# A change to a kernel

A Trainium2 kernel in Tile for eight cores. Each change is traced through the code before it is run; then its result is given, and at the end why.

## The inputs

From the reference program:

~~~python
kernel_name = 'mk_seq_preln_d1_jaxref_r8_93c2b7'
_drawn_inputs = setup_float32
def setup_float32(seed: int=0):
    np.random.seed(seed)
    _w = jnp.asarray
    def _L0_attn_setup():
        import jax, jax.numpy as jnp
        import numpy as np
        B, T, D = (2, 256, 128)
        H, DH = (16, 64)
        BASE = 10000.0
        def _rotate_half(u):
            u1, u2 = (u[..., :u.shape[-1] // 2], u[..., u.shape[-1] // 2:])
            return jnp.concatenate((-u2, u1), axis=-1)
        def _rope_cos_sin(seq_len, dim, dtype):
            inv_freq = 1.0 / BASE ** (jnp.arange(0, dim, 2, dtype=jnp.float32) / dim)
            t = jnp.arange(seq_len, dtype=jnp.float32)
            freqs = jnp.einsum('i,j->ij', t, inv_freq)
            emb = jnp.concatenate((freqs, freqs), axis=-1)
            return (emb.astype(dtype), jnp.cos(emb).astype(dtype), jnp.sin(emb).astype(dtype))
        key = jax.random.key(0)
        k1, k2, k3 = jax.random.split(key, 3)
        x = jax.random.normal(k1, (B, T, D), dtype=jnp.float32)
        qkv_w = jax.random.normal(k2, (3 * H * DH, D), dtype=jnp.float32) * np.sqrt(2.0 / (3 * H * DH))
        out_w = jax.random.normal(k3, (D, H * DH), dtype=jnp.float32) * np.sqrt(2.0 / D)
        return {'x': x, 'qkv_w': qkv_w, 'out_w': out_w}
    _L0_attn_in = _L0_attn_setup()
    def _L0_ffn_setup():
        import jax, jax.numpy as jnp
        import numpy as np
        CAPACITY_FACTOR = 1.25
        key = jax.random.key(0)
        ks = jax.random.split(key, 6)
        B, S, H, E = (4, 512, 128, 8)
        scale = 1.0 / np.sqrt(H)
        return {'tokens': jax.random.normal(ks[0], (B, S, H), dtype=jnp.float32), 'gate_w': jax.random.normal(ks[1], (E, H), dtype=jnp.float32) * scale, 'w1': jax.random.normal(ks[2], (E, H, H), dtype=jnp.float32) * scale, 'b1': jax.random.normal(ks[3], (E, H), dtype=jnp.float32) * 0.01, 'w2': jax.random.normal(ks[4], (E, H, H), dtype=jnp.float32) * scale, 'b2': jax.random.normal(ks[5], (E, H), dtype=jnp.float32) * 0.01}
    _L0_ffn_in = _L0_ffn_setup()
    _d = {'L0_attn_x': _L0_attn_in['x'], 'L0_attn_qkv_w': _L0_attn_in['qkv_w'], 'L0_attn_out_w': _L0_attn_in['out_w'], 'L0_ffn_gate_w': _L0_ffn_in['gate_w'], 'L0_ffn_w1': _L0_ffn_in['w1'], 'L0_ffn_b1': _L0_ffn_in['b1'], 'L0_ffn_w2': _L0_ffn_in['w2'], 'L0_ffn_b2': _L0_ffn_in['b2']}
    _x0 = _d['L0_attn_x']
    _d['L0_attn_x'] = jax.random.normal(jax.random.fold_in(jax.random.key(0), 1), (2, 1024, 128), dtype=_x0.dtype)
    del _x0
    return _d
def setup_float32(seed=0):
    import zlib
    import numpy as np
    out = dict(_drawn_inputs(seed))
    spreads = {}
    factors = {}
    for name, (base, spread) in spreads.items():
        noise = np.random.default_rng([zlib.crc32(name.encode()), seed]).standard_normal(out[name].shape)
        drawn = base * np.exp(spread * noise) if base else spread * noise
        out[name] = jnp.asarray(drawn.astype(out[name].dtype))
    for name, factor in factors.items():
        out[name] = (out[name] * factor).astype(out[name].dtype)
    return out
def setup_inputs():
    return {k: jnp.asarray(v).astype(jnp.bfloat16) for k, v in setup_float32(0).items()}
~~~

## The kernel

This version passes the check below. Parts that the changes do not touch are left out, as marked.

~~~python
import numpy as np
import ml_dtypes
import concourse.bass as bass
import concourse.tile as tile
from concourse import mybir
BF = mybir.dt.bfloat16
F32 = mybir.dt.float32
I32 = mybir.dt.int32
ALU = mybir.AluOpType
ACTF = mybir.ActivationFunctionType
AX = mybir.AxisListType
P = 128
T = 1024
CH = 512
# ... lines 15 to 21 stand in the diff
CHUNKS = [(0, 512, 128), (512, 384, 96), (896, 128, 0)]
def input_shard_spec():
    return {
        "L0_attn_x": ("core_a", None, None),
        "L0_attn_out_w": (None, ("core_b", "hbm")),
    }
def _rope_tables():
    dh = 64
    inv = 1.0 / 10000.0 ** (np.arange(0, dh, 2, dtype=np.float32) / dh)
    f = np.outer(np.arange(T, dtype=np.float32), inv).astype(np.float32)
    e = np.concatenate([f, f], axis=1)
    cos, sin = np.cos(e).T, np.sin(e).T
    sin = np.concatenate([-sin[:32], sin[32:]], axis=0)
    cos = np.concatenate([cos, cos], axis=0)
    sin = np.concatenate([sin, sin], axis=0)
    out = np.zeros((NCH, P, 2, CH), np.float32)
    for c in range(NCH):
        out[c, :, 0] = cos[:, c * CH:(c + 1) * CH]
        out[c, :, 1] = sin[:, c * CH:(c + 1) * CH]
    return out.astype(ml_dtypes.bfloat16)
def kernel(tc, ins, outs):
    nc = tc.nc
    x_d = ins["L0_attn_x"]
    w_d = ins["L0_attn_qkv_w"]
    ow_d = ins["L0_attn_out_w"]
# ... lines 47 to 56 stand in the diff
            return pp.tile([P, 2, CH] if dt == F32 else [P, 2048], dt, name=name, tag="S", bufs=2)
        def mid(name, dt=F32):
            return pp.tile([P, CH] if dt == F32 else [P, 1024], dt, name=name, tag="M", bufs=2)
        xr = cp.tile([P, 8, P], BF, name="xr")
        cs = cp.tile([P, NCH, 2, CH], BF, name="cs")
        ow = cp.tile([P, 256], BF, name="ow")
        gw = cp.tile([8, P], BF, name="gw")
        for h in range(2):
            nc.sync.dma_start(out=xr[:, 2 * h:2 * h + 2], in_=x_d[0, 256 * h:256 * h + 256].rearrange("(t p) d -> p t d", p=P))
# ... lines 66 to 81 stand in the diff
            nc.sync.dma_start(out=t[:], in_=x_d[0, q0:q0 + n].rearrange("(g p) d -> g p d", p=m)[bass.ds(hg_y, 1)].rearrange("g p d -> p (g d)"))
            xo.append(t)
        nc.scalar.preload_act_table_set("natural_log_exp_and_others")
        idb = cp.tile([P, P], BF, name="idb")
        nc.gpsimd.memset(idb[:], 1.0)
        nc.gpsimd.affine_select(out=idb[:], in_=idb[:], pattern=[[1, P]], compare_op=ALU.is_equal, fill=0.0, base=0, channel_multiplier=-1)
        wz = cp.tile([P, CH], BF, name="wz")
# ... lines 89 to 93 left out
        nc.gpsimd.affine_select(out=idr[:].rearrange("p (g u c) -> p g u c", u=2, c=16), in_=idr[:].rearrange("p (g u c) -> p g u c", u=2, c=16),
                                pattern=[[32, 4], [-16, 2], [1, 16]], compare_op=ALU.is_equal, fill=0.0, base=16, channel_multiplier=-1)
        cen = cp.tile([P, P], BF, name="cen")
        nc.gpsimd.memset(cen[:], -1.0 / P)
        nc.gpsimd.affine_select(out=cen[:], in_=cen[:], pattern=[[1, P]], compare_op=ALU.not_equal, fill=1.0 - 1.0 / P, base=0, channel_multiplier=-1)
        msk = cp.tile([P, P], BF, name="msk")
        nc.gpsimd.memset(msk[:], 0.0)
        nc.gpsimd.affine_select(out=msk[:], in_=msk[:], pattern=[[1, P]], compare_op=ALU.is_ge, fill=-1.0e30, base=0, channel_multiplier=-1)
        wrm = big("wrm")
        for i in range(7):
            nc.tensor.matmul(wrm[:, 0], wz[:, 0:P], wz[:], start=True, stop=True)
        qz = [[cp.tile([P, 2, CH], BF, name=f"qz{p}{c}") for c in range(NCH)] for p in range(2)]
        for c in range(NCH):
            for p in range(2):
                e = nc.vector if c == 0 else nc.gpsimd
                e.memset(qz[p][c][64:128, 0, :].bitcast(F32), 0.0)
                e.memset(qz[p][c][0:64, 1, :].bitcast(F32), 0.0)
        kt = [[cp.tile([P, CH], BF, name=f"kt{p}{c}") for c in range(NCH)] for p in range(2)]
        va = [cp.tile([P, 4, 4, 65], BF, name=f"va{c}") for c in range(NCH)]
# ... lines 113 to 143 stand in the diff
        def bound3(ps):
# ... lines 145 to 154 stand in the diff
            for i in range(2):
                nc.tensor.transpose(wps[:, i * P:(i + 1) * P], wt[:, 2, i * P:(i + 1) * P], idb[:])
            nc.scalar.copy(wT[:, 2].rearrange("d (p h) -> d h p", h=2), wps[:, 0:256].rearrange("d (h p) -> d h p", h=2))
        xT = [cp.tile([P, CH], BF, name=f"xT{c}") for c in range(NCH)]
        st = [wp.tile([P, 4, 6], F32, name=f"st{c}") for c in range(NCH)]
        mv = [wp.tile([P, 4, 2], F32, name=f"mv{c}") for c in range(NCH)]
        rs = [wp.tile([P, 4], F32, name=f"rs{c}") for c in range(NCH)]
        xl = [wp.tile([P, 4, P], BF, name=f"xl{c}") for c in range(NCH)]
        def bn(c, ii):
            for i in ii:
                nc.vector.bn_stats(st[c][:, i], xr[:, 4 * c + i])
# ... lines 166 to 168 left out
        def rstd(c):
            nc.scalar.activation(rs[c][:], mv[c][:, :, 1], ACTF.Ln, bias=epst[:])
            nc.scalar.activation(rs[c][:], rs[c][:], ACTF.Exp, scale=-0.5)
        def norm(c):
            for i in range(4):
                e = nc.vector if c == 0 else nc.gpsimd
                e.tensor_scalar(xl[c][:, i], xr[:, 4 * c + i], mv[c][:, i, 0:1], rs[c][:, i:i + 1], ALU.subtract, ALU.mult)
        def xtrans(c):
            tp = mid(f"tp{c}", BF)
            for i in range(4):
                nc.tensor.transpose(tp[:, i * P:(i + 1) * P], xl[c][:, i], idb[:])
            if c == 0:
                nc.vector.tensor_copy(xT[c][:], tp[:, 0:CH])
            else:
                nc.vector.tensor_scalar(xT[c][:], tp[:, 0:CH], fsc[:], None, ALU.mult)
        def proj(c, p, s):
            m = wp.tile([P, 2, CH], BF, name=f"m{c}{p}{s}", tag="m", bufs=4)
            raw = c == 0 and s == 0
            if c == 0:
                ps = big(f"pj{c}{p}{s}")
                parts = [ps[:, 0], ps[:, 1]]
            else:
                parts = [mid(f"pj{c}{p}{s}{u}")[:] for u in range(2)]
            for u, w in enumerate((wT, wR)):
                nc.tensor.matmul(parts[u], w[:, s, p * P:(p + 1) * P], xT[c][:], start=True, stop=True)
            if raw:
                src = wp.tile([P, 2, CH], BF, name=f"raw{c}{p}", tag="raw", bufs=2)
                nc.scalar.mul(src[:], ps[:], fsc[:])
            def rest(e=nc.vector):
                if c == 0:
                    nc.vector.tensor_tensor(m[:], (src if raw else ps)[:], cs[:, c], ALU.mult)
                else:
                    for u in range(2):
                        nc.vector.tensor_tensor(m[:, u], parts[u], cs[:, c, u], ALU.mult)
                if s == 1:
                    e.tensor_tensor(kt[p][c][:], m[:, 0], m[:, 1], ALU.add)
                else:
                    nc.vector.tensor_tensor(qz[p][c][0:64, 0], m[0:64, 0], m[0:64, 1], ALU.add)
                    e.tensor_tensor(qz[p][c][64:128, 1], m[64:128, 0], m[64:128, 1], ALU.add)
            return rest
        def vproj(c):
            nc.gpsimd.memset(va[c][:, :, :, 64:65], 1.0)
            o = va[c][:, :, :, 0:64]
            evac = nc.scalar.copy if c == 0 else nc.vector.tensor_copy
            rest = []
            for b in range(2):
                ps = pp.tile([P, 2, 256], F32, name=f"pv{c}{b}", tag="M", bufs=2)
                for i in range(2):
                    nc.tensor.matmul(ps[:, i], xT[c][:, (2 * b + i) * P:(2 * b + i + 1) * P], wT[:, 2], start=True, stop=True)
                rest.append(lambda b=b, ps=ps: evac(o[:, 2 * b:2 * b + 2], ps[:].rearrange("p i (h d) -> p i h d", h=4)))
            return rest
        OT = [[cp.tile([P, n], BF, name=f"OT{p}{k}") for k, (q0, n, m) in enumerate(CHUNKS)] for p in range(2)]
        class Attend:
            def __init__(self, k, heads):
                self.k, self.heads = k, heads
                q0, n, _ = CHUNKS[k]
                self.n, self.nt, self.t0 = n, n // P, q0 // P
                self.c, self.off = q0 // CH, q0 % CH
                nh = self.nh = len(heads)
                self.tg = f"{k}{heads[0]}"
                self.per = 1 if nh * self.nt * 65 <= 512 else nh
                self.hb = nh // self.per
# ... lines 231 to 248 stand in the diff
                                             qz[h // 2][c][:, a, off + i0 * P:off + n], start=True, stop=not (self.pmask and j >= t0), skip_group_check=True)
                            if self.pmask and j >= t0:
# ... lines 251 to 284 stand in the diff
                for b, acc in enumerate(self.accs):
                    rc = rcs[:, k, (heads[0] + b * hb) * nt:(heads[0] + (b + 1) * hb) * nt].rearrange("p (h i) -> p h i", i=nt).unsqueeze(3)
                    nc.vector.reciprocal(rc, acc[:, :, :, 64:65])
# ... lines 288 to 300 stand in the diff
                    p = heads[2 * pr] // 2
                    tp = mid(f"ot{tg}{pr}", BF)
                    for i in range(nt):
                        nc.tensor.transpose(tp[:, i * P:(i + 1) * P], o[:, i, 2 * pr:2 * pr + 2].rearrange("p h d -> p (h d)"), idb[:])
                    if k == 2 and pr == 1:
                        nc.scalar.copy(OT[p][k][:], tp[:, 0:n])
                    else:
                        nc.vector.tensor_copy(OT[p][k][:], tp[:, 0:n])
        every = []
        def exchange(dst, src, **pat):
            sem = cc.sems[every.index(dst)]
            inc = cc.remote_dma_broadcast_einops(dst[:], src, remote_sem=sem, **pat)
            cc.wait_inc(sem, inc, acquire=[dst[:]])
        SW = [72, 72, 80]
        snd = [cp.tile([m or P, 8 if m else 1, w], F32, name=f"snd{k}") for k, ((q0, n, m), w) in enumerate(zip(CHUNKS, SW))]
        rx = [cp.tile([m or P, 8, w], F32, name=f"rx{k}") for k, ((q0, n, m), w) in enumerate(zip(CHUNKS, SW))]
        xg = cp.tile([P, 2, 8], F32, name="xg")
        xgl = cp.tile([P, 2, 8], F32, name="xgl")
        def outproj(k):
            q0, n, m = CHUNKS[k]
            m_ = m or P
            ps = [pp.tile([P, 2, 136], F32, name=f"op{k}{b}", tag="M", bufs=2) for b in range(2 if m else 1)]
            for i in range(4 if m else 1):
                o = ps[i // 2][0:m_, i % 2]
                for p in range(2):
                    lt = OT[p][k][:, i * m_:(i + 1) * m_]
                    nc.tensor.matmul(o[:, :], lt, oT[:, p, 0:136], start=(p == 0), stop=False, skip_group_check=True)
# ... lines 328 to 343 stand in the diff
        x1 = [cp.tile([m, 68], F32, name=f"x1{k}") for k, (q0, n, m) in enumerate(CHUNKS[:2])]
        allx = [cp.tile([m, 8, 68], F32, name=f"allx{k}") for k, (q0, n, m) in enumerate(CHUNKS[:2])]
        lgs = [cp.tile([m, 8], F32, name=f"lg{k}") for k, (q0, n, m) in enumerate(CHUNKS[:2])]
        def top2(dst, lg, tg, m):
            m8 = wp.tile([m, 8], F32, name=f"m8{tg}")
            nc.vector.max(m8[:], lg)
            nc.vector.tensor_scalar(dst, lg, m8[:, 1:2], None, ALU.is_ge)
        def finish_gate(k):
            q0, n, m = CHUNKS[k]
            lg = lgs[k]
            nc.vector.tensor_reduce(lg[:], rx[k][:, bass.ds(hv, 4), 64:72].rearrange("p r e -> p e r"), axis=AX.X, op=ALU.add)
            nc.vector.tensor_tensor(lg[:], lg[:], xg[0:m, k], ALU.add)
            top2(x1[k][:, 64:68].bitcast(BF), lg[:], k, m)
        def finish(k):
# ... lines 358 to 365 stand in the diff
                nc.sync.dma_start(out=out[b, q0:q0 + n].rearrange("(g p) d -> p g d", p=m), in_=allx[k][:, 4 * b:4 * b + 4, 0:64].bitcast(BF))
        xl1 = cp.tile([P, 2, P], BF, name="xl1")
        ohl = cp.tile([P, 2, 8], BF, name="ohl")
        lgl = cp.tile([P, 2, 8], F32, name="lgl")
        tot = cp.tile([1, 8], F32, name="tot")
        def last_chunk(xl1, ohl, lgl):
            xp = mid("xpl")
            for b in range(2):
                nc.tensor.matmul(xp[:, b * P:(b + 1) * P], idb[:], xlast[:, 4 * b], start=True, stop=False)
                for r in range(4):
                    nc.tensor.matmul(xp[:, b * P:(b + 1) * P], idb[:], rx[2][:, 4 * b + r, 0:64].bitcast(BF), start=False, stop=(r == 3))
            nc.scalar.copy(xl1[:], xp[:, 0:256].rearrange("p (b d) -> p b d", b=2))
            nc.sync.dma_start(out=out[:, 896:1024].rearrange("b p d -> p b d"), in_=xl1[:])
            nc.vector.tensor_reduce(lgl[:], rx[2][:, :, 64:72].rearrange("p (b r) e -> p b e r", r=4), axis=AX.X, op=ALU.add)
            nc.vector.tensor_tensor(lgl[:], lgl[:], xgl[:], ALU.add)
            for b in range(2):
                top2(ohl[:, b], lgl[:, b], f"l{b}", P)
        def count(tot):
            cps = pp.tile([1, 64], F32, name="cps", tag="acc", bufs=2)
            nc.tensor.matmul(cps[:], ones[0:CHUNKS[0][2], 0:1], allx[0][:, :, 64:68].bitcast(BF), start=True, stop=False, skip_group_check=True)
            nc.tensor.matmul(cps[:, 0:32], ones[:, 1:2], rx[2][:, :, 72:74].bitcast(BF), start=False, stop=False, skip_group_check=True)
            nc.tensor.matmul(cps[:, 0:16], ones[:, 0:1], ohl[:].rearrange("p b e -> p (b e)"), start=False, stop=False, skip_group_check=True)
            nc.tensor.matmul(cps[:], ones[0:CHUNKS[1][2], 0:1], allx[1][:, :, 64:68].bitcast(BF), start=False, stop=True, skip_group_check=True)
            nc.vector.tensor_reduce(tot[:], cps[:].rearrange("p (r e) -> p e r", e=8), axis=AX.X, op=ALU.add)
        gT = cp.tile([P, 2, 8], BF, name="gT")
        oT = cp.tile([P, 2, 144], BF, name="oT")
        xlast = cp.tile([P, 8, P], BF, name="xlast")
        gt0 = cp.tile([P, 8], BF, name="gt0")
        xoT = cp.tile([P, 224], BF, name="xoT")
        xlT = cp.tile([P, 256], BF, name="xlT")
# ... lines 396 to 403 stand in the diff
            for i in range(2):
                nc.tensor.transpose(ps[:, i * P:(i + 1) * P], ow[:, i * P:(i + 1) * P], idb[:])
            nc.vector.tensor_copy(gt0[:], ps[:, 512:520])
            nc.vector.tensor_copy(oT[:, :, 0:128], ps[:, 0:256].rearrange("p (a b) -> p a b", b=P))
        def hilo(dst_hi, dst_lo, ps):
            nc.vector.tensor_copy(dst_hi, ps)
            nc.vector.tensor_tensor(dst_lo, ps, dst_hi, ALU.subtract)
        def gate2():
            ps = mid("g2")
            nc.tensor.matmul(ps[:, 0:8], cen[:], gt0[:], start=True, stop=True)
            hilo(gT[:, 0], gT[:, 1], ps[:, 0:8])
        def gate3():
            ps = mid("g3")
            for p in range(2):
                for i in range(2):
                    nc.tensor.matmul(ps[:, p * 8:p * 8 + 8], ow[:, p * P:(p + 1) * P], gT[:, i], start=(i == 0), stop=(i == 1))
            v = ps[:, 0:16].rearrange("p (a b) -> p a b", b=8)
            hilo(oT[:, :, 128:136], oT[:, :, 136:144], v)
        def xo1():
            ps = mid("xo1", BF)
            for k in range(2):
                m = CHUNKS[k][2]
                nc.tensor.transpose(ps[:, k * P:k * P + m], xo[k][:], idb[0:m, 0:m])
            nc.vector.tensor_copy(xoT[:], ps[:, 0:224])
        def xo2():
            ps = mid("xo2")
            for k in range(2):
                m = CHUNKS[k][2]
                for i in range(2):
                    nc.tensor.matmul(ps[0:m, k * 8:k * 8 + 8], xoT[:, k * P:k * P + m], gT[:, i], start=(i == 0), stop=(i == 1))
            for k in range(2):
                m = CHUNKS[k][2]
                nc.vector.tensor_copy(xg[0:m, k], ps[0:m, k * 8:k * 8 + 8])
        def xl1_():
            ps = mid("xl1p", BF)
            for b in range(2):
                nc.tensor.transpose(ps[:, b * P:(b + 1) * P], xlast[:, 4 * b], idb[:])
            nc.vector.tensor_copy(xlT[:], ps[:, 0:256])
        def xl2_():
            ps = mid("xl2p")
            for b in range(2):
                for i in range(2):
                    nc.tensor.matmul(ps[:, b * 8:b * 8 + 8], xlT[:, b * P:(b + 1) * P], gT[:, i], start=(i == 0), stop=(i == 1))
            nc.vector.tensor_copy(xgl[:], ps[:, 0:16].rearrange("p (a b) -> p a b", b=8))
        A = {(k, h): Attend(k, [h, h + 1]) for k in (0, 1) for h in (0, 2)}
        A[2] = Attend(2, [0, 1, 2, 3])
        G = [g for a in A.values() for g in a.steps()]
        n_ = 0
        fins = {}
        for a in A.values():
            n_ += len(a.steps())
            fins[n_ - 1] = a
        def S(*gs):
            for g in gs:
                G[g][0].step(G[g][1])
        def V(*gs):
            for g in gs:
                G[g][0].av(G[g][1])
                if g in fins:
                    fins[g].fin()
        every += rx + allx + [xlast]
# ... lines 465 to 571 stand in the diff
            count(tot)
        tmn = wp.tile([1, 2], F32, name="tmn")
        nc.vector.tensor_reduce(tmn[:, 0:1], tot[:], axis=AX.X, op=ALU.min)
        nc.vector.tensor_scalar(tmn[:, 1:2], tmn[:, 0:1], CAP + 0.5, None, ALU.is_lt)
        redo = cp.tile([1, 1], I32, name="redo")
        nc.vector.scalar_tensor_tensor(redo[:], tmn[:, 0:1], -1.0e5, tmn[:, 1:2], ALU.is_lt, ALU.add)
        rv = nc.values_load(redo[0:1, 0:1], min_val=0, max_val=2)
        with tc.If(rv > 0, preferred_fallthrough_block=False):
            with tc.If(rv > 1):
                with tc.sbuf_pool(name="slowa", bufs=1) as sp:
# ... lines 582 to 584 left out
                    nc.vector.reciprocal(ivs[:], fsc[:])
                    nc.vector.tensor_scalar(isc[:], ivs[:], 0.125, None, ALU.mult)
                    for p in range(2):
                        nc.vector.tensor_scalar(kt[p][1][:], kt[p][1][:], ivs[:], None, ALU.mult)
                    nc.vector.tensor_scalar(va[1][:, :, :, 0:64], va[1][:, :, :, 0:64], ivs[:], None, ALU.mult)
                    nc.vector.memset(zero[:], 0.0)
                    for i in range(8):
                        c, off = i // 4, (i % 4) * P
                        nk = (i + 1) * P
                        so = sp.tile([P, 4, 64], BF, name=f"so{i}", tag="so", bufs=2)
                        for h in range(4):
                            ps = big(f"ss{i}{h}")
                            psf = ps[:].rearrange("p a b -> p (a b)")
                            q = qz[h // 2][c][:, h % 2, off:off + P]
                            for cc_ in range(i // 4 + 1):
                                w = min(CH, nk - cc_ * CH)
                                dg = cc_ == i // 4
                                nc.tensor.matmul(ps[:, cc_, 0:w], q, kt[h // 2][cc_][:, 0:w], start=True, stop=not dg, skip_group_check=True)
                                if dg:
                                    nc.tensor.matmul(ps[:, cc_, w - P:w], msk[:], idb[:], start=False, stop=True, skip_group_check=True)
                            mx = sp.tile([P, 1], F32, name=f"mx{i}{h}", tag="mx", bufs=4)
                            nc.vector.reduce_max(mx[:], psf[:, 0:nk], axis=AX.X)
                            nc.vector.tensor_scalar(mx[:], mx[:], isc[:], -1.0, ALU.mult, ALU.mult)
                            sx = sp.tile([P, T], BF, name=f"sx{i}{h}", tag="sx", bufs=2)
                            nc.scalar.activation(sx[:, 0:nk], psf[:, 0:nk], ACTF.Exp, scale=isc[:], bias=mx[:])
                            tp = mid(f"st{i}{h}", BF)
                            for j in range(i + 1):
                                nc.tensor.transpose(tp[:, j * P:(j + 1) * P], sx[:, j * P:(j + 1) * P], idb[:])
                            sxt = sp.tile([P, T], BF, name=f"sxt{i}{h}", tag="sxt", bufs=2)
                            nc.vector.tensor_copy(sxt[:, 0:nk], tp[:, 0:nk])
                            acc = pp.tile([P, 65], F32, name=f"sa{i}{h}", tag="acc", bufs=2)
                            for j in range(i + 1):
                                nc.tensor.matmul(acc[:], sxt[:, j * P:(j + 1) * P], va[j // 4][:, j % 4, h, :], start=(j == 0), stop=(j == i))
                            rc = sp.tile([P, 1], F32, name=f"sr{i}{h}", tag="sr", bufs=4)
                            nc.vector.reciprocal(rc[:], acc[:, 64:65])
                            nc.vector.tensor_scalar(so[:, h], acc[:, 0:64], rc[:], None, ALU.mult)
                        k = 0 if i < 4 else 1 if i < 7 else 2
                        o0 = i * P - CHUNKS[k][0]
                        tp = mid(f"sot{i}", BF)
                        for p in range(2):
                            nc.tensor.transpose(tp[:, p * P:(p + 1) * P], so[:, 2 * p:2 * p + 2].rearrange("p h d -> p (h d)"), idb[:])
                            nc.vector.tensor_copy(OT[p][k][:, o0:o0 + P], tp[:, p * P:(p + 1) * P])
                    nc.vector.tensor_copy(snd[2][:, 0, 72:74], zero[:])
                    with tc.collective(replica_groups=GROUPS, shared_outs=[t[:] for t in every[:5]], sems=5) as cc:
                        for k in range(3):
                            outproj(k)
                        for k in range(2):
                            finish_gate(k)
                            finish(k)
                        last_chunk(xl1, ohl, lgl)
                        count(tot)
            with tc.sbuf_pool(name="slowf", bufs=1) as sp:
                w1 = sp.tile([P, 8, P], BF, name="w1")
# ... lines 638 to 640 left out
                nc.sync.dma_start(out=w1[:], in_=ins["L0_ffn_w1"].rearrange("e f h -> f e h"))
# ... lines 642 to 644 left out
                one = sp.tile([1, P], BF, name="one")
                nc.vector.memset(one[:], 1.0)
                kp = sp.tile([1, 8], BF, name="kp")
                nc.vector.tensor_scalar(kp[:], tot[:], CAP + 0.5, None, ALU.is_lt)
                kps = mid("kps")
# ... lines 650 to 652 left out
                bp = mid("bp", BF)
                nc.tensor.transpose(bp[:, 0:8], b1r[:], idb[0:8, 0:8])
# ... lines 655 to 660 left out
                wts, accs = [], []
                for t, (m, xv, lg) in enumerate(toks):
# ... lines 663 to 667 left out
                    nc.scalar.activation(fr[:], fm[:, 1:2], ACTF.Ln, bias=epst[0:m])
                    nc.scalar.activation(fr[:], fr[:], ACTF.Exp, scale=-0.5)
                    fx = sp.tile([m, P], BF, name=f"fx{t}")
                    nc.vector.tensor_scalar(fx[:], xv, fm[:, 0:1], fr[:], ALU.subtract, ALU.mult)
                    fp_ = mid(f"fp{t}", BF)
                    nc.tensor.transpose(fp_[:, 0:m], fx[:], idb[0:m, 0:m])
# ... lines 674 to 676 left out
                    sel = sp.tile([m, 8], F32, name=f"fsel{t}")
                    nc.vector.tensor_scalar(sel[:], lg, m8[:, 1:2], None, ALU.is_ge)
                    e8 = sp.tile([m, 8], F32, name=f"fe8{t}")
                    nc.vector.tensor_scalar(e8[:], lg, m8[:, 0:1], fr[:], ALU.subtract, ALU.mult)
                    nc.scalar.activation(e8[:], e8[:], ACTF.Exp)
                    sm = sp.tile([m, 1], F32, name=f"fsm{t}")
                    nc.vector.reduce_sum(sm[:], e8[:], axis=AX.X)
                    nc.vector.reciprocal(sm[:], sm[:])
                    nc.vector.tensor_tensor(sel[:], sel[:], keep[0:m], ALU.mult)
                    nc.vector.tensor_tensor(sel[:], sel[:], e8[:], ALU.mult)
# ... lines 687 to 708 left out
                    yp = pp.tile([P, 4, P], F32, name=f"fy{e}", tag="acc", bufs=2)
# ... lines 710 to 719 left out
                with tc.collective(replica_groups=GROUPS, shared_outs=[t[:] for t in fall], sems=2) as cs_:
                    for k in range(2):
                        inc = cs_.remote_dma_broadcast_einops(fall[k][:], fo[k][:], remote_sem=cs_.sems[k], repeat="R P F -> S P R F")
# ... lines 723 to 727 left out
~~~

## The check

Each version is built for the chip and then run in the instruction-level simulator with its race detector on. The run must end, and the outputs must be finite and agree with the reference within bounds. A version can fail by a data race, a semaphore race, a deadlock, NaN or inf, wrong values, a read of memory that it has not written, or a refusal by the build. The simulator fills memory that was never written with NaN and refuses most reads of bytes that still belong to an earlier tile. Tile gives a tile its slot at its first write; tiles of one tag take their slots in the order in which the code first writes them, while other ready work may be reordered; a deadlock over slots is found when the kernel is built. The race detector takes semaphore waits and drains, with what follows from them, as order. Queue order serves between TensorE's matmuls and transposes, except in the row-tile case below; on another engine it does not order a compute instruction's write after an earlier compute instruction's read, whatever the distance. It also counts as data races, when nothing orders them, two engines on one PSUM bank and 32-partition quadrant, reads included; two matmuls from different row tiles of one tiling mode into one bank and quadrant; and two Pool instructions in which different Q7 cores both read or both write the same 16 partitions, the cores being counted from each operand's start partition. A wait on an engine's compute instruction covers its earlier compute instructions. Most reads of SBUF or PSUM bytes last written under another tensor's name are refused, padding included.

## Change 1, to the kernel above

~~~diff
--- before.py
+++ after.py
@@ -15,7 +15,6 @@
 NCH = 2
 GROUPS = [list(range(8))]
 ENG = {mybir.EngineType.PE, mybir.EngineType.Activation, mybir.EngineType.DVE}
-LIM = 1.0e31
 TOP = 70.0
 KNEE = 2.4
 CAP = 320.0
@@ -47,10 +46,6 @@
     gw_d = ins["L0_ffn_gate_w"]
     out = outs[0]
     cs_d = nc.inline_tensor(_rope_tables(), name="rope_cs")
-    sel = np.zeros((8, P, 2), np.float32)
-    for r in range(8):
-        sel[r, :, r // 4] = 1.0
-    sel_d = nc.inline_tensor(sel, name="bsel")
     with tc.sbuf_pool(name="const", bufs=1) as cp, tc.sbuf_pool(name="work", bufs=1) as wp, \
             tc.psum_pool(name="ps", bufs=1) as pp:
         def big(name, dt=F32):
@@ -66,16 +61,13 @@
         hg_s = nc.scalar.snap(nc.scalar.partition_id() % 4)
         wt = cp.tile([P, 3, 256], BF, name="wt")
         nc.scalar.dma_start(out=wt[:], in_=w_d.rearrange("(s g p h) d -> g p s (h d)", s=3, g=4, p=P, h=2)[bass.ds(hg_s, 1)].rearrange("g p s e -> p (g s) e"))
+        nc.sync.dma_start(out=xr[:, 4:8], in_=x_d[0, 512:1024].rearrange("(t p) d -> p t d", p=P))
+        nc.sync.dma_start(out=cs[:, 0], in_=cs_d[0])
         nc.sync.dma_start(out=ow[:], in_=ow_d[:, :])
-        nc.sync.dma_start(out=cs[:, 0], in_=cs_d[0])
-        nc.sync.dma_start(out=xr[:, 4:8], in_=x_d[0, 512:1024].rearrange("(t p) d -> p t d", p=P))
         nc.sync.dma_start(out=cs[:, 1], in_=cs_d[1])
         nc.sync.dma_start(out=gw[:], in_=gw_d[:, :])
         pid_y = nc.sync.partition_id()
         hg_y = nc.sync.snap(pid_y % 4)
-        pid_y = nc.sync.snap(pid_y)
-        bs = cp.tile([P, 2], F32, name="bs")
-        nc.sync.dma_start(out=bs[:], in_=sel_d[bass.ds(pid_y, 1)].rearrange("o p t -> p (o t)"))
         xo = []
         for k, (q0, n, m) in enumerate(CHUNKS[:2]):
             t = cp.tile([m, P], BF, name=f"xo{k}")
@@ -113,31 +105,35 @@
         ones = cp.tile([P, 2], BF, name="ones")
         kneem = cp.tile([P, P], BF, name="kneem")
         nc.gpsimd.memset(kneem[:], 4.0 / KNEE / TOP)
-        idm = cp.tile([P, 2, P], BF, name="idm")
         rcs = cp.tile([P, 3, 16], F32, name="rcs")
-        nc.gpsimd.memset(rcs[:], 1.0)
         wT = cp.tile([P, 3, 256], BF, name="wT")
         wR = cp.tile([P, 2, 256], BF, name="wR")
-        def weights_qk():
+        def weights_q():
             wps = big("wps", BF)
+            for i in range(4):
+                nc.tensor.transpose(wps[:, i * P:(i + 1) * P], wt[:, i // 2, (i % 2) * P:(i % 2 + 1) * P], idb[:])
+            return wps
+        def weights_r():
             wrp = big("wrp")
             for i in range(4):
-                nc.tensor.transpose(wps[:, i * P:(i + 1) * P], wt[:, i // 2, (i % 2) * P:(i % 2 + 1) * P], idb[:])
-            for i in range(4):
                 nc.tensor.matmul(wrp[:, 0, i * P:(i + 1) * P], wt[:, i // 2, (i % 2) * P:(i % 2 + 1) * P], idr[:], start=True, stop=True)
-            return wps, wrp
+            return wrp
         fsc = cp.tile([P, 1], F32, name="fsc")
         def bound1():
             ps = pp.tile([P, CH], F32, name="gram", tag="acc", bufs=2)
-            for i in range(4):
-                w = wT[:, i // 2, (i % 2) * P:(i % 2 + 1) * P]
-                nc.tensor.matmul(ps[:, i * P:(i + 1) * P], w, w, start=True, stop=True, skip_group_check=True)
+            for s in range(2):
+                for h in range(2):
+                    for p in range(2):
+                        w = wt[64 * p:64 * p + 64, s, h * P:(h + 1) * P]
+                        nc.tensor.matmul(ps[:, (2 * p + s) * P:(2 * p + s + 1) * P], w, w, start=(h == 0 and p == 0 and s == 0), stop=(h == 1), skip_group_check=True)
             return ps
         def bound2(ps):
             sq = wp.tile([P, 4 * P], BF, name="sq")
             smb = wp.tile([P, 1], BF, name="sqb")
             with nc.allow_low_precision(reason="a bound"):
                 nc.scalar.activation(sq[:], ps[:], ACTF.Square, accum_out=smb[:])
+            return smb
+        def bound2b(smb):
             ps = pp.tile([P, CH], F32, name="gram2", tag="acc", bufs=2)
             nc.tensor.matmul(ps[:, 0:1], kneem[:], smb[:], start=True, stop=True)
             return ps
@@ -145,10 +141,10 @@
             nc.vector.tensor_scalar(fsc[:], ps[:, 0:1], 8.0 * KNEE / TOP, 1.0, ALU.add, ALU.max)
             nc.vector.reciprocal(fsc[:], fsc[:])
         def bound4():
-            nc.gpsimd.tensor_scalar(rcs[:, 1, 12:13], fsc[:], 1.0, 2.0 * LIM, ALU.is_lt, ALU.mult)
-            nc.gpsimd.tensor_scalar(rcs[:, 1, 12:13], rcs[:, 1, 12:13], 1.0, None, ALU.add)
-        def weights_evac(wps, wrp):
+            nc.gpsimd.tensor_scalar(snd[2][:, 0, 72:73], fsc[:], 1.0, None, ALU.is_lt)
+        def evac_q(wps):
             nc.scalar.copy(wT[:, 0:2].rearrange("d s (p h) -> d s h p", h=2), wps[:, 0:512].rearrange("d (s h p) -> d s h p", s=2, h=2))
+        def evac_r(wrp):
             nc.scalar.copy(wR[:].rearrange("d s (p h) -> d s h p", h=2), wrp[:, 0].rearrange("d (s h p) -> d s h p", s=2, h=2))
         def weights_v():
             wps = mid("wpv", BF)
@@ -231,18 +227,20 @@
                 self.accs, self.blk = None, {}
                 self.pmask = k == 2
                 self.nk = self.t0 + self.nt
-                self.jj = 2 if k == 2 else 1
-            def step(self, j0):
+                if k == 2:
+                    self.js = [(j, j + 1) for j in range(0, self.nk, 2)]
+                else:
+                    self.js = [(j,) for j in range(self.nk - 2)] + [(self.nk - 2, self.nk - 1)]
+            def step(self, js):
                 n, nt, t0, c, off, nh, heads, hb, tg = self.n, self.nt, self.t0, self.c, self.off, self.nh, self.heads, self.hb, self.tg
-                ps = big(f"s{tg}{j0}")
-                pt = wp.tile([P, 2, CH], BF, name=f"p{tg}{j0}", tag="pt", bufs=8)
-                i0 = max(0, j0 - t0) if self.jj == 1 else 0
-                blk = {}
-                for jx in range(self.jj):
-                    j = j0 + jx
+                ps = big(f"s{tg}{js[0]}")
+                pt = wp.tile([P, 2, CH], BF, name=f"p{tg}{js[0]}", tag="pt", bufs=8)
+                blk, diag = {}, []
+                w0 = 0
+                for j in js:
+                    i0 = max(0, j - t0)
                     for pr in range(nh // 2):
-                        w0 = (jx * 2 + pr) * P if self.jj == 2 else i0 * P
-                        w1 = w0 + P if self.jj == 2 else n
+                        w1 = w0 + n - i0 * P
                         for a in range(2):
                             h = heads[2 * pr + a]
                             nc.tensor.matmul(ps[:, a, w0:w1], kt[h // 2][j // 4][:, (j % 4) * P:(j % 4 + 1) * P],
@@ -251,34 +249,28 @@
                                 nc.tensor.matmul(ps[:, a, w0:w0 + P], idb[:], msk[:], start=False, stop=True, skip_group_check=True)
                             for i in range(i0, nt):
                                 b0 = w0 + (i - i0) * P
-                                blk[jx, 2 * pr + a, i] = pt[:, a, b0:b0 + P]
-                if self.jj == 2:
-                    nc.scalar.activation(pt[:], ps[:], ACTF.Exp, scale=0.125)
-                else:
-                    nc.scalar.activation(pt[:, :, i0 * P:n], ps[:, :, i0 * P:n], ACTF.Exp, scale=0.125)
-                self.blk[j0] = blk
-                for jx in range(self.jj):
-                    j = j0 + jx
-                    if j >= t0 and not self.pmask:
-                        if self.jj == 1:
-                            dg, pat = pt[:, :, i0 * P:(i0 + 1) * P], [[0, 2], [1, P]]
-                        else:
-                            dg, pat = pt[:, :, jx * 256:jx * 256 + 256].rearrange("p a (b q) -> p a b q", q=P), [[0, 2], [0, 2], [1, P]]
-                        nc.gpsimd.affine_select(out=dg, in_=dg, pattern=pat, compare_op=ALU.is_ge,
-                                                fill=0.0, base=0, channel_multiplier=-1)
-            def av(self, j0):
+                                blk[j, 2 * pr + a, i] = pt[:, a, b0:b0 + P]
+                        if j >= t0 and not self.pmask:
+                            diag.append(w0)
+                        w0 = w1
+                nc.scalar.activation(pt[:, :, 0:w0], ps[:, :, 0:w0], ACTF.Exp, scale=0.125)
+                self.blk[js] = blk
+                for d in diag:
+                    dg = pt[:, :, d:d + P]
+                    nc.gpsimd.affine_select(out=dg, in_=dg, pattern=[[0, 2], [1, P]], compare_op=ALU.is_ge,
+                                            fill=0.0, base=0, channel_multiplier=-1)
+            def av(self, js):
                 nt, t0, heads, hb = self.nt, self.t0, self.heads, self.hb
                 if self.accs is None:
                     self.accs = [pp.tile([P, hb, nt, 65], F32, name=f"acc{self.tg}{b}", tag="acc", bufs=2) for b in range(self.per)]
-                blk = self.blk[j0]
-                for jx in range(self.jj):
-                    j = j0 + jx
+                blk = self.blk[js]
+                for j in js:
                     for i in range(max(0, j - t0), nt):
                         for a, h in enumerate(heads):
-                            nc.tensor.matmul(self.accs[a // hb][:, a % hb, i, :], blk[jx, a, i], va[j // 4][:, j % 4, h, :],
+                            nc.tensor.matmul(self.accs[a // hb][:, a % hb, i, :], blk[j, a, i], va[j // 4][:, j % 4, h, :],
                                              start=(j == 0 and i == 0 and a % hb == 0), stop=(j == t0 + i), skip_group_check=True)
             def steps(self):
-                return [(self, j) for j in range(0, self.nk, self.jj)]
+                return [(self, js) for js in self.js]
             def fin(self):
                 k, n, nt, nh, heads, hb, tg = self.k, self.n, self.nt, self.nh, self.heads, self.hb, self.tg
                 o = wp.tile([P, nt, nh, 64], BF, name=f"o{tg}")
@@ -288,13 +280,6 @@
                     nc.vector.tensor_tensor(o[:, :, b * hb:(b + 1) * hb, :].rearrange("p i h d -> p h i d"), acc[:, :, :, 0:64],
                                             rc.to_broadcast([P, hb, nt, 64]), ALU.mult)
                 self.o = o
-                if k == 2:
-                    rf = rcs[:].rearrange("p a b -> p (a b)")
-                    mm = wp.tile([P, 2], F32, name="mm")
-                    nc.vector.tensor_reduce(mm[:, 0:1], rf, axis=AX.X, op=ALU.max)
-                    nc.vector.tensor_reduce(mm[:, 1:2], rf, axis=AX.X, op=ALU.min)
-                    nc.vector.tensor_scalar(snd[k][:, 0, 72:73], mm[:, 0:1], LIM, None, ALU.is_gt)
-                    nc.vector.tensor_scalar(snd[k][:, 0, 73:74], mm[:, 1:2], 1.0 / LIM, None, ALU.is_lt)
             def tr(self):
                 k, n, nt, nh, heads, tg, o = self.k, self.n, self.nt, self.nh, self.heads, self.tg, self.o
                 for pr in range(nh // 2):
@@ -328,16 +313,14 @@
                     nc.tensor.matmul(o[:, 128:136], lt, oT[:, p, 136:144], start=False, stop=(p == 1), skip_group_check=True)
             if m:
                 for b in range(2):
-                    e = nc.scalar.copy if k == 1 and b == 1 else nc.vector.tensor_copy
-                    e(snd[k][:, 2 * b:2 * b + 2, 0:64].bitcast(BF), ps[b][0:m_, :, 0:128])
-                    e(snd[k][:, 2 * b:2 * b + 2, 64:72], ps[b][0:m_, :, 128:136])
-                    nc.gpsimd.tensor_copy(snd[k][:, 4 + 2 * b:6 + 2 * b], snd[k][:, 2 * b:2 * b + 2])
+                    e, h0 = (nc.scalar.copy, hs) if b == 1 else (nc.vector.tensor_copy, hv)
+                    e(snd[k][:, bass.ds(h0 + 2 * b, 2), 0:64].bitcast(BF), ps[b][0:m_, :, 0:128])
+                    e(snd[k][:, bass.ds(h0 + 2 * b, 2), 64:72], ps[b][0:m_, :, 128:136])
                 pat = dict(rearrange="R P S F -> S P R F")
                 src = snd[k][:]
             else:
                 nc.scalar.copy(snd[k][:, 0, 0:64].bitcast(BF), ps[0][:, 0, 0:128])
                 nc.scalar.copy(snd[k][:, 0, 64:72], ps[0][:, 0, 128:136])
-                nc.gpsimd.memset(snd[k][:, 0, 74:80], 0.0)
                 pat = dict(repeat="R P F -> S P R F")
                 src = snd[k][:, 0]
             exchange(rx[k], src, **pat)
@@ -358,8 +341,8 @@
             q0, n, m = CHUNKS[k]
             xp = mid(f"xp{k}")
             nc.tensor.matmul(xp[0:m, 0:P], idb[0:m, 0:m], xo[k][:], start=True, stop=False)
-            for r in range(8):
-                nc.tensor.matmul(xp[0:m, 0:P], idm[0:m, r // 4, 0:m], rx[k][:, r, 0:64].bitcast(BF), start=False, stop=(r == 7))
+            for r in range(4):
+                nc.tensor.matmul(xp[0:m, 0:P], idb[0:m, 0:m], rx[k][:, bass.ds(ht + r, 1), 0:64].bitcast(BF).rearrange("p o d -> p (o d)"), start=False, stop=(r == 3))
             nc.vector.tensor_copy(x1[k][:, 0:64].bitcast(BF), xp[0:m, 0:P])
             exchange(allx[k], x1[k][:], repeat="R P F -> S P R F")
             for b in range(2):
@@ -396,8 +379,9 @@
         def small_consts():
             nc.gpsimd.memset(ones[:, 0:1], 1.0)
             nc.gpsimd.memset(ones[:, 1:2], -1.0e6)
-            for b in range(2):
-                nc.gpsimd.tensor_scalar(idm[:, b], idb[:], bs[:, b:b + 1], None, ALU.mult)
+            for k in range(2):
+                nc.gpsimd.memset(snd[k][:], 0.0)
+            nc.gpsimd.memset(snd[2][:, 0, 73:80], 0.0)
         def gate1():
             ps = mid("g1", BF)
             nc.tensor.transpose(ps[:, 512:520], gw[:], idb[0:8, 0:8])
@@ -465,107 +449,112 @@
         with tc.collective(replica_groups=GROUPS, shared_outs=[t[:] for t in every], sems=len(every)) as cc:
             with tc.manual_schedule(engines=ENG):
                 hv = nc.vector.snap((nc.vector.partition_id() // 4) * 4)
+                ht = nc.tensor.snap((nc.tensor.partition_id() // 4) * 4)
+                hs = nc.scalar.snap((nc.scalar.partition_id() // 4) * 4)
                 bn(0, range(4))
                 aggr(0)
-                wq = weights_qk()
+                wps = weights_q()
+                bg = bound1()
+                wrp = weights_r()
                 rstd(0)
-                weights_evac(*wq)
                 norm(0)
+                evac_q(wps)
+                bg = bound2(bg)
+                evac_r(wrp)
                 bn(1, (0, 1))
-                bg = bound1()
                 xtrans(0)
+                bg = bound2b(bg)
+                k00 = proj(0, 0, 1)
+                bound3(bg)
                 bn(1, (2, 3))
                 aggr(1)
-                k00 = proj(0, 0, 1)
-                bg = bound2(bg)
                 weights_v()
-                bound3(bg)
+                rstd(1)
+                norm(1)
                 k00()
                 q00 = proj(0, 0, 0)
-                rstd(1)
-                norm(1)
                 q01 = proj(0, 1, 0)
+                q00()
                 v0 = vproj(0)
                 v0[0]()
-                q00()
                 k01 = proj(0, 1, 1)
                 exchange(xlast, xr[:, 7], repeat="R P F -> S P R F")
+                S(0)
+                k01(nc.gpsimd)
                 small_consts()
                 bound4()
-                S(0)
+                S(1)
                 v0[1]()
-                k01()
-                S(1)
                 xtrans(1)
                 q01()
                 S(2)
                 q10 = proj(1, 0, 0)
                 V(0)
                 S(3)
+                q10()
                 V(1)
                 S(4)
-                q10()
-                V(2, 3)
-                S(5, 6)
+                V(2)
+                S(5)
                 k10 = proj(1, 0, 1)
+                S(6)
                 k10(nc.gpsimd)
-                S(7, 8)
-                V(4, 5)
+                V(3)
+                S(7)
+                V(4)
+                S(8)
+                V(5)
                 S(9)
-                V(6, 7)
-                S(10)
                 q11 = proj(1, 1, 0)
                 q11()
-                V(8)
+                S(10)
+                V(6)
                 S(11)
-                V(9)
-                S(12)
-                V(10)
-                S(13)
-                V(11)
-                S(14)
+                V(7)
                 k11 = proj(1, 1, 1)
                 k11(nc.gpsimd)
-                S(15, 16)
+                S(12)
+                V(8)
+                S(13)
+                V(9)
+                S(14)
                 v1 = vproj(1)
                 v1[0]()
                 v1[1]()
-                S(17, 18)
-                V(12, 13, 14)
+                S(15)
                 gate1()
+                V(10)
+                S(16)
+                V(11)
+                A[0, 0].tr()
+                S(17)
+                gate2()
+                V(12)
+                A[0, 2].tr()
+                S(18)
+                gate3()
+                V(13, 14)
                 S(19)
+                outproj(0)
                 V(15)
-                A[0, 0].tr()
                 S(20)
-                gate2()
-                V(16)
-                A[0, 2].tr()
+                V(16, 17)
+                A[1, 0].tr()
                 S(21)
-                gate3()
-                V(17)
-                S(22)
+                xo1()
+                xl1_()
+                A[1, 2].tr()
                 V(18)
-                outproj(0)
-                S(23)
-                V(19, 20)
-                xo1()
-                S(24)
+                xo2()
+                outproj(1)
+                V(19)
+                finish_gate(0)
+                V(20)
+                finish(0)
                 V(21)
-                xl1_()
-                A[1, 0].tr()
-                S(25)
-                A[1, 2].tr()
-                V(22)
-                xo2()
-                finish_gate(0)
-                V(23)
-                outproj(1)
-                V(24)
-                V(25)
+                xl2_()
                 A[2].tr()
-                finish(0)
                 outproj(2)
-                xl2_()
                 finish_gate(1)
                 finish(1)
             last_chunk(xl1, ohl, lgl)
~~~

### Trace

1. The hunks in order.
 - `LIM` goes. `sel_d`, `bs`, `idm` and the `rcs` memset go. Three input loads are reordered on the sync queue.
 - `weights_qk` splits into `weights_q` and `weights_r` (tag "S"), and the evacuation splits too.
 - `bound1` reads `wt` in partition halves instead of `wT`, into the "acc" tile `gram`. `bound2` splits into two parts.
 - `bound4` writes `snd[2][:, 0, 72:73]`.
 - `Attend` merges the last two key blocks for k = 0 and 1. `fin` loses the min/max flags.
 - `outproj` writes only four of the eight `snd` slots, at a register offset, and `finish` reads four `rx` slots at `ht + r`.
 - `small_consts` zeroes `snd`. The schedule is rewritten with 22 steps, and `ht` and `hs` are added.

2. Are any removed names still read? `LIM` was used in `bound4` and `fin`, both rewritten. `bs` fed only `idm`, and `idm` fed only `finish`, which now uses `idb`. The whole-tile read of `rcs` was in `fin` and is gone. The remaining read of `rcs` follows the reciprocal that writes the same slice. This closes.

3. `bound1` loops s, then h, then p:
 `w = wt[64 * p:64 * p + 64, s, h * P:(h + 1) * P]`
 `nc.tensor.matmul(ps[:, (2 * p + s) * P:(2 * p + s + 1) * P], w, w, ...)`
 - First trip (s=0, h=0, p=0): K = 64 on partitions 0-63, output columns 0-127, `start=True`.
 - Second (0,0,1): K = 64 on partitions 64-127, output columns 256-383.
 - Third (0,1,0): partitions 0-63 again, columns 0-127, accumulating.
 - A middle trip (1,0,0): partitions 0-63, columns 128-255.
 - Last (1,1,1): partitions 64-127, columns 384-511.
 Each writes all 128 output partitions. `gram` is `[P, CH]` fp32, 2048 bytes per partition, which is one whole bank.

4. Are the accumulation flags right? Only the first trip starts, and it clears the bank's bits on all four quadrants. Each other column block's first matmul finds clear bits and overwrites; its second adds. If the matmuls land in order, the sums are right. This concerns values only, and the order itself is the next question.

5. Are the p=0 and p=1 matmuls ordered? Both operands of p=0 start at partition 0 and those of p=1 at partition 64, with 64 rows each. The Trainium skill's page on TensorE states that the row position comes from where `lhsT` and `rhs` start in SBUF, and that matmuls on different row groups run concurrently. So these are two row tiles of one 64-row tiling mode. Their column tile is the same, with output partitions 0-127, so all four quadrants are shared, and there is one bank.
 The Trainium skill's PSUM page says that two TensorE writes from different row tiles into one bank and quadrant raise a collision, and that the hardware does not arbitrate. Distinct columns do not help, since the rule goes by bank and quadrant. The check counts exactly this pair as a data race, and excepts row tiles from TensorE queue order.

6. Could a wait separate them? Between consecutive trips of the loop there is only Python loop control: no other instruction, no drain, and no read of `ps` by another engine. Tile orders two TensorE accesses to one tile by queue alone, and different row tiles of one tiling mode in one bank and quadrant are the exception, where queue order does not serve: separate PSUM tiles keep them apart, and a wait or an explicit drain between them orders them. Here both share `gram`. `manual_schedule` adds no printed wait inside the loop. The p alternation makes the pair adjacent on every trip, so seven adjacent pairs are exposed. The first is met very early, right after `weights_q()`.

7. Did the older form have this? The removed lines used `w = wT[:, ...]` with K = 128, a full-height tile, so no row tiles arose. Attention keeps zero halves in `qz` with K = 128 as well. In `finish`, `idb[0:m, 0:m]` has m = 128 or 96, both starting at partition 0, so no second row tile arises there. The fault is new with `bound1`.

8. Does the build refuse something first? A start partition of 64 with 64 rows is a legal position. `ht` is snapped on TensorE, `hs` on ScalarE and `hv` on VectorE, and each is used on its own engine: `bass.ds(ht + r, 1)` in a matmul's moving operand, `h0` chosen alongside its copy. The slot range is at most 4 + 2 + 2 = 8. The SBUF footprint shrinks (`idm` and `bs` gone). No refusal is visible.

9. `Attend.js`.
 - k=0: nk = 4, steps (0,), (1,), (2,3). The pair is 256 + 128 = 384 columns per `a`, inside one 512-column bank.
 - k=1: nk = 7, steps 0 to 4, then (5,6), with 256 + 128 = 384.
 - k=2: four pairs, each 2 × 2 × 128 = 512.
 The totals are 3+3+6+6+4 = 22, matching `S(0)` to `S(21)`. The finishing indices are 2, 5, 11, 17 and 21. `A[0, 0].tr()` follows V(11), `A[1, 0].tr()` and `A[1, 2].tr()` follow V(17), and `A[2].tr()` follows V(21). The exp covers `0:w0`, exactly the columns written. This closes.

10. Producers before consumers. S(3) needs `qz1,0` and `kt1,0`: `k01` is issued before S(1) and `q01` before S(2). S(6) needs `qz0,1`: `q10()` precedes S(4). S(10), j = 4, needs `kt0,1`: `k10` comes before V(3). S(12) follows `q11()`, and S(16) follows `k11`. V(10), j = 4, needs `va[1]`, and `v1` comes before S(15). This closes.

11. Slots of "S": `wps`, `wrp`, then `pj001`, which needs `evac_q` (issued earlier), then `pj000`, which needs `evac_r` (issued earlier). `pj010` needs `k00()`, and `pj011` needs only the scale copy of `pj000`. S(0) reuses the slot of `pj010` after its scale copy; S(1) reuses that of `pj011` after `k01()`. On "M", `tp1` follows `v0[0]()`, and `q10` takes its two tiles after `v0[1]()` and the evacuation of `tp1`. No cycle appears.

12. Does the exchange send unwritten bytes? `snd[0]` and `snd[1]` are zeroed whole before `outproj` overwrites four slots. In `snd[2]`, column 72 comes from `bound4`, 73:80 from the memset, and 0:72 from the ScalarE copies. Receivers add four ranks of their own half in `finish` and `finish_gate`, which matches the slots that senders fill. This closes.

13. Weighing. The rest of the rewrite traces clean: step plan, slots, send buffers and register offsets. The one fault is in `bound1`, where matmuls on partitions 0-63 and 64-127 write one bank and the same quadrants with nothing between them. It does not depend on the schedule, since the pairs are adjacent in the code and on the queue. The forecast is a data race reported on the `gram` bank.

Verdict before the run: it fails with a data race (chance of passing: 7 in 100).

### Result

The version failed with a data race.

~~~text
concourse.bass_interp.WorkerRaceCondition: Worker process crashed during simulation: 1 (exit code 1), 2 (exit code 1), 3 (exit code 1), 4 (exit code 1), 5 (exit code 1), 6 (exit code 1), 7 (exit code 1), 8 (exit code 1)
Worker 1 raised bass_rust.PsumBankConflict: PSUM bank conflict (core 0): PE WRITE(gram_242) and the earlier PE WRITE(gram_242) both use PSUM bank 4, partitions 0-31, and nothing orders them: the earlier instruction is PE instruction #24 and engine PE is only synchronized with PE instructions through #0. PSUM collision: two Tensor Engine matmuls from different row tiles (stationary operands at SBUF partitions 0 and 64, tiling mode 64x128) write the same PSUM bank quadrant (partitions 0-127 and 0-127) without ordering. The PE array runs different row tiles of one tiling mode concurrently; on trn [cut]
Prior Instruction I-243 :  PE Matmult out=[dt.float32@gram_242_set:[[512, 128], [1, 128]]] in=[dt.bfloat16@wt_111_set:[[768, 64], [1, 128]], dt.bfloat16@wt_111_set:[[768, 64], [1, 128]]] start_tensor_calc=True stop_tensor_calc=False tile_size=(64, 128) tile_position=(0, 0) ldweights=False  layer=timed_kernel
Current Instruction I-244 :  PE Matmult out=[dt.float32@gram_242_set+256:[[512, 128], [1, 128]]] in=[dt.bfloat16@wt_111_set+49152:[[768, 64], [1, 128]], dt.bfloat16@wt_111_set+49152:[[768, 64], [1, 128]]] start_tensor_calc=False stop_tensor_calc=False tile_size=(64, 128) tile_position=(64, 0) ldweights=False  layer=timed_kernel
Prior Instruction Traceback:
File "kernel.py", line 457, in kernel
bg = bound1()
File "kernel.py", line 128, in bound1
nc.tensor.matmul(ps[:, (2 * p + s) * P:(2 * p + s + 1) * P], w, w, start=(h == 0 and p == 0 and s == 0), stop=(h == 1), skip_group_check=True)
~~~

## Trying a fix

Steps 3, 5 and 6 found this fault: I-243 (`tile_position=(0, 0)`) and I-244 (`(64, 0)`, `gram_242_set+256`) both write bank 4, partitions 0-127, unordered. Each row tile needs its own PSUM tile, and "acc" has two slots. The square sums must then be joined.

~~~diff
--- before.py
+++ after.py
@@ -121,20 +121,22 @@
         fsc = cp.tile([P, 1], F32, name="fsc")
         def bound1():
-            ps = pp.tile([P, CH], F32, name="gram", tag="acc", bufs=2)
+            ps = [pp.tile([P, CH], F32, name=f"gram{p}", tag="acc", bufs=2) for p in range(2)]
             for s in range(2):
                 for h in range(2):
                     for p in range(2):
                         w = wt[64 * p:64 * p + 64, s, h * P:(h + 1) * P]
-                        nc.tensor.matmul(ps[:, (2 * p + s) * P:(2 * p + s + 1) * P], w, w, start=(h == 0 and p == 0 and s == 0), stop=(h == 1), skip_group_check=True)
+                        nc.tensor.matmul(ps[p][:, s * P:(s + 1) * P], w, w, start=(h == 0 and s == 0), stop=(h == 1), skip_group_check=True)
             return ps
         def bound2(ps):
             sq = wp.tile([P, 4 * P], BF, name="sq")
-            smb = wp.tile([P, 1], BF, name="sqb")
+            smb = wp.tile([P, 2], BF, name="sqb")
             with nc.allow_low_precision(reason="a bound"):
-                nc.scalar.activation(sq[:], ps[:], ACTF.Square, accum_out=smb[:])
+                for p in range(2):
+                    nc.scalar.activation(sq[:, 2 * p * P:2 * (p + 1) * P], ps[p][:, 0:2 * P], ACTF.Square, accum_out=smb[:, p:p + 1])
             return smb
         def bound2b(smb):
             ps = pp.tile([P, CH], F32, name="gram2", tag="acc", bufs=2)
-            nc.tensor.matmul(ps[:, 0:1], kneem[:], smb[:], start=True, stop=True)
+            for p in range(2):
+                nc.tensor.matmul(ps[:, 0:1], kneem[:], smb[:, p:p + 1], start=(p == 0), stop=(p == 1))
             return ps
         def bound3(ps):
~~~

Each row tile now keeps to one bank, with its own starting matmul, and the two square sums add in `gram2`. Both "acc" slots are taken, so `gram2` waits for the first Square, which it needs anyway; `bound2` precedes `bound2b`, so no cycle arises. PSUM stays at eight banks. The risk left is a second fault in the rewritten schedule or exchanges that the early stop hid, but steps 8 to 12 find none. Chance of passing: 82 in 100.

The patched version passed the check.

The run confirms that the two tiles `gram0` and `gram1` remove the collision and that nothing hidden behind it fails the check; the patched version was not run on a chip. The patch cures the fault: the row tiles may still overlap, now in separate banks. It adds a second Square and a second `gram2` matmul. `gram2` waits for a used "acc" slot, but it reads what both squares write anyway. No part of the change is given up.

## Why change 1 failed

The deciding rule is in the check's text and the Trainium skill's PSUM page: writes from different row tiles of one mode to one bank and quadrant collide whatever columns they use, and TensorE queue order does not cover them. Before the change, the full-height operands from `wT` made no row tiles. A chip would be harmed: that page measures error 1004 at four or more fp32 columns per matmul, and these have 128.

The trace in hindsight. The forecast was right. Step 5 decided it, and step 6 found nothing between the pair. Recounted: the eight trips give seven adjacent pairs with p alternating, so all seven cross row tiles; the columns named for trips (0,0,0), (0,0,1) and (1,0,0) match. Step 9 recounts as 22 steps with 384 and 512 columns, and step 8 as at most eight slots. Step 11 leaves out `wrm`, the first tile of tag "S"; the slot relations that it names still hold. Steps 10 and 12 were not settled by the failing run, which stopped in `bound1`. A deadlock over slots is found when the kernel is built, so that version's build had already borne out that step 11 finds no cycle. The patched version leaves the lines that steps 10 to 12 quote alone, and its pass bears them out in the simulator. It does put three tiles into tag "acc" before the accumulators of `V(0)`, and that slot order was built and run without a deadlock.

To carry over. When matmuls' operands are cut to row tiles, as here to 64 partitions at starts 0 and 64, check that no two different row tiles of one tiling mode write the same bank and 32-partition quadrant with nothing but queue order between them. Separate PSUM tiles keep them apart, and a wait between them orders them; disjoint columns of one bank do neither.
